# A change to a kernel

A Trainium2 kernel in Tile. Each change is traced through the code before it is run; then its result is given, and at the end why.

## The inputs

From the reference program:

~~~python
kernel_name = 'mk_flamingo_gated_d1_seqx_r2_8d81c7'
~~~

The reference program's inputs, by name, type and shape:

~~~text
x: float32 [8, 512, 512]
ctx_1024: float32 [8, 512, 512]
mask_BxS2_ik0: int32 [8, 512]
g_xattn: float32 [1]
g_ffn: float32 [1]
L0_xattn_gamma: float32 [512]
L0_xattn_ctx_gamma: float32 [512]
L0_xattn_Wq: float32 [512, 1024]
L0_xattn_Wkv: float32 [512, 128]
L0_xattn_Wout: float32 [1024, 512]
L0_xattn_Wff1: float32 [512, 4096]
L0_xattn_Wff2: float32 [2048, 512]
L0_ffn_slot_query: float32 [1, 16, 512]
L0_ffn_d_Wq: float32 [512, 512]
L0_ffn_d_Wk: float32 [512, 512]
L0_ffn_d_Wv: float32 [512, 512]
L0_ffn_d_Wo: float32 [512, 512]
L0_ffn_d_bq: float32 [512]
L0_ffn_d_bk: float32 [512]
L0_ffn_d_bv: float32 [512]
L0_ffn_d_bo: float32 [512]
L0_ffn_c_Wq: float32 [512, 512]
L0_ffn_c_Wk: float32 [512, 512]
L0_ffn_c_Wv: float32 [512, 512]
L0_ffn_c_Wo: float32 [512, 512]
L0_ffn_c_bq: float32 [512]
L0_ffn_c_bk: float32 [512]
L0_ffn_c_bv: float32 [512]
L0_ffn_c_bo: float32 [512]
L0_ffn_e_ln_g: float32 [16, 512]
L0_ffn_e_ln_b: float32 [16, 512]
L0_ffn_e_W1: float32 [16, 512, 2048]
L0_ffn_e_b1: float32 [16, 2048]
L0_ffn_e_Wg: float32 [16, 512, 2048]
L0_ffn_e_bg: float32 [16, 2048]
L0_ffn_e_W2: float32 [16, 2048, 512]
L0_ffn_e_b2: float32 [16, 512]
~~~

## The kernel

This version passes the check below. Parts that the changes do not touch are left out, as marked.

~~~python
import math
from contextlib import ExitStack
import concourse.bass as bass
import concourse.tile as tile
from concourse import mybir
from concourse.masks import make_identity
from concourse._compat import with_exitstack
F32 = mybir.dt.float32
I32 = mybir.dt.int32
AF = mybir.ActivationFunctionType
ALU = mybir.AluOpType
AX = mybir.AxisListType
PSUM = bass.MemoryType.PSUM
P = 128
B, N, D = 8, 512, 512
NT = N // P
ND = D // P
XH, XD = 16, 64
XSCALE = XD ** -0.5
NHP = XH * XD // P
FF = 2048
NFC = FF // P
FH, FD = 16, 32
FSCALE = 1.0 / math.sqrt(FD)
NS = 16
NE = 16
EPS = 1e-5
MASKED = -1e38
LARGE = 3e38
# ... lines 30 to 39 left out
):
    nc = tc.nc
    def rows(w):
        return w.rearrange("(c p) f -> p c f", p=P)
    const = ctx.enter_context(tc.tile_pool(name="const", bufs=1))
    resident = ctx.enter_context(tc.tile_pool(name="resident", bufs=1))
    xall = resident.tile([P, B, NT, D], F32, name="xall")
    def load_tokens(b):
        nc.sync.dma_start(xall[:, b], x[b].rearrange("(t p) d -> p t d", p=P))
    load_tokens(0)
    ident = const.tile([P, P], F32, name="ident")
    make_identity(nc, ident)
    neg_half = const.tile([P, B * NT], F32, name="neg_half")
    nc.gpsimd.memset(neg_half, -0.5)
    ones = const.tile([1, P], F32, name="ones")
    nc.gpsimd.memset(ones, 1.0)
    gates = const.tile([P, 2], F32, name="gates")
# ... lines 57 to 59 left out
    tg_x, tg_f = gates[:, 0:1], gates[:, 1:2]
    vectors = [gamma, ctx_gamma, d_bq, d_bk, d_bv, c_bq, c_bk, c_bv]
    vec_rows = const.tile([4 * len(vectors), P], F32, name="vec_rows")
    for i, v in enumerate(vectors):
        nc.gpsimd.dma_start(vec_rows[4 * i : 4 * i + 4, :], v.rearrange("(g p) -> g p", p=P))
    vec = const.tile([P, 4 * len(vectors)], F32, name="vec")
    gammaT, ctx_gammaT, dbqT, dbkT, dbvT, cbqT, cbkT, cbvT = (
        vec[:, 4 * i : 4 * i + 4] for i in range(len(vectors))
    )
    mv1 = const.tile([P, B * NT, 2], F32, name="mv1")
    rs1 = const.tile([P, B * NT], F32, name="rs1")
    mv2 = const.tile([P, B * NT, 2], F32, name="mv2")
    rs2 = const.tile([P, B * NT], F32, name="rs2")
    mvy = const.tile([P, B * NT, 2], F32, name="mvy")
    rsy = const.tile([P, B * NT], F32, name="rsy")
    qt = const.tile([P, ND, FH * NS], F32, name="qt")
    bk_rows = const.tile([P, 2], F32, name="bk_rows")
    def col(t, k, n=1):
        return t[:, k : k + n]
    def stats(pool, srcs, mv, rs):
        n = len(srcs)
        st = pool.tile([P, NT, 6], F32, tag="bn", name="bn")
        for i, s in enumerate(srcs):
            nc.vector.bn_stats(st[:, i, :], s)
            nc.vector.bn_aggr(mv[:, i, :], st[:, i, :])
        ve = pool.tile([P, NT], F32, tag="ve", name="ve")
        nc.vector.tensor_scalar(ve[:, :n], mv[:, :, 1], EPS, None, ALU.add)
        nc.gpsimd.tensor_tensor(rs, ve[:, :n], neg_half[:, :n], ALU.pow)
    def normed(dst, src, mean, rstd):
        nc.vector.tensor_scalar(dst, src, mean, rstd, ALU.subtract, ALU.mult)
    def wide(v, *shape):
        for _ in shape:
            v = v.unsqueeze(len(v.shape))
        return v.to_broadcast([v.shape[0], v.shape[1], *shape])
    with ExitStack() as sa:
        aw = sa.enter_context(tc.tile_pool(name="aw", bufs=1))
        a1 = sa.enter_context(tc.tile_pool(name="a1", bufs=1))
        a2 = sa.enter_context(tc.tile_pool(name="a2", bufs=2))
        pp = sa.enter_context(tc.tile_pool(name="pp", bufs=8))
        sm = sa.enter_context(tc.tile_pool(name="sm", bufs=8))
        ps = sa.enter_context(tc.tile_pool(name="ps_a", bufs=2, space=PSUM))
        wkk = aw.tile([P, ND, 2, XD], F32, name="wkk")
        wv = aw.tile([P, ND, XD], F32, name="wv")
        wq = aw.tile([P, ND, XH * XD], F32, name="wq")
        wo = aw.tile([P, NHP, D], F32, name="wo")
        def load_context(b):
            cn = a1.tile([P, NT, D], F32, tag="cn", name=f"cn_{b}")
            nc.sync.dma_start(cn, context[b].rearrange("(t p) d -> p t d", p=P))
            mi = a1.tile([P, N], I32, tag="mi", name=f"mi_{b}")
            nc.sync.dma_start(mi, mask[b].partition_broadcast(P))
            return cn, mi
        def prep_norms(b, loaded):
            cn, mi = loaded
            k = b * NT
            mvc = sm.tile([P, NT, 2], F32, tag="mvc", name=f"mvc_{b}")
            rsc = sm.tile([P, NT], F32, tag="rsc", name=f"rsc_{b}")
            stats(sm, [cn[:, t] for t in range(NT)], mvc, rsc)
            stats(sm, [xall[:, b, t] for t in range(NT)], mv1[:, k : k + NT], rs1[:, k : k + NT])
            xn = a1.tile([P, NT, D], F32, tag="xn", name=f"xn_{b}")
            for t in range(NT):
                normed(cn[:, t], cn[:, t], mvc[:, t, 0:1], col(rsc, t))
                normed(xn[:, t], xall[:, b, t], mv1[:, k + t, 0:1], col(rs1, k + t))
            stats(sm, [xn[:, t] for t in range(NT)], mv2[:, k : k + NT], rs2[:, k : k + NT])
            for t in range(NT):
                normed(xn[:, t], xn[:, t], mv2[:, k + t, 0:1], col(rs2, k + t))
            bias = a2.tile([P, N], F32, tag="bias", name=f"bias_{b}")
            some = sm.tile([P, 1], F32, tag="some", name=f"some_{b}")
            some_r = sm.tile([P, 1], F32, tag="some_r", name=f"some_r_{b}")
            nc.vector.tensor_scalar(bias, mi, 0.0, None, ALU.not_equal, ALU.max, accum_out=some)
            nc.vector.reciprocal(some_r, some)
            nc.vector.tensor_mul(some, some, some_r)
            nc.vector.tensor_scalar(bias, bias, 1.0, -MASKED, ALU.subtract, ALU.mult)
            nc.vector.tensor_scalar(bias, bias, some, None, ALU.mult)
            return cn, xn, bias
        def transposed(dst, src, t, scale):
            tp = ps.tile([P, ND, P], F32, tag="mm", name="tp")
            for c in range(ND):
                nc.tensor.transpose(tp[:, c, :], src[:, t, c * P : (c + 1) * P], ident)
            nc.vector.tensor_tensor(dst[:, :, t * P : (t + 1) * P], tp, wide(scale, P), ALU.mult)
        def prep_kv(b, cn):
            cT = a1.tile([P, ND, N], F32, tag="cT", name=f"cT_{b}")
            for t in range(NT):
                transposed(cT, cn, t, ctx_gammaT)
            kT = a2.tile([P, N], F32, tag="kT", name=f"kT_{b}")
            kp = ps.tile([P, N], F32, tag="mm", name=f"kp_{b}")
            for c in range(ND):
                nc.tensor.matmul(
                    kp, lhsT=wkk[:, c].rearrange("p k d -> p (k d)"), rhs=cT[:, c, :],
                    start=(c == 0), stop=(c == ND - 1),
                )
            nc.scalar.copy(kT, kp)
            v = a2.tile([P, NT, XD], F32, tag="v", name=f"v_{b}")
            vp = ps.tile([P, NT, XD], F32, tag="mm", name=f"vp_{b}")
            for t in range(NT):
                for c in range(ND):
                    nc.tensor.matmul(
                        vp[:, t, :], lhsT=cT[:, c, t * P : (t + 1) * P], rhs=wv[:, c, :],
                        start=(c == 0), stop=(c == ND - 1),
                    )
            nc.scalar.copy(v, vp)
            return kT, v
        def prep_x(b, xn):
            xnT = a1.tile([P, ND, N], F32, tag="xnT", name=f"xnT_{b}")
            for t in range(NT):
                transposed(xnT, xn, t, gammaT)
            return xnT
        def queries(b, xnT):
            qT = a1.tile([P, NHP, N], F32, tag="qT", name=f"qT_{b}")
            for hp in range(NHP):
                qp = ps.tile([P, N], F32, tag="mm", name=f"qp_{b}_{hp}")
                for c in range(ND):
                    nc.tensor.matmul(
                        qp, lhsT=wq[:, c, hp * P : (hp + 1) * P], rhs=xnT[:, c, :],
                        start=(c == 0), stop=(c == ND - 1),
                    )
                if hp % 2:
                    nc.scalar.copy(qT[:, hp, :], qp)
                else:
                    nc.vector.tensor_copy(qT[:, hp, :], qp)
            return qT
        def attend(b, h, qT, kT, bias):
            probs = []
            r0 = XD * (h % 2)
            for t in range(NT):
                sp = ps.tile([P, N], F32, tag="sim", name=f"sim_{b}_{h}_{t}")
                nc.tensor.matmul(
                    sp, lhsT=qT[r0 : r0 + XD, h // 2, t * P : (t + 1) * P],
                    rhs=kT[r0 : r0 + XD, :], start=True, stop=True,
                )
                pr = pp.tile([P, N], F32, tag="pr", name=f"pr_{b}_{h}_{t}")
                nmx = sm.tile([P, 1], F32, tag="nmx", name="nmx")
                den = sm.tile([P, 1], F32, tag="den", name="den")
                nc.vector.tensor_tensor_reduce(
                    pr, sp, bias, -XSCALE, LARGE, ALU.add, ALU.min, nmx
                )
                nc.scalar.activation(pr, pr, AF.Exp, bias=nmx, scale=-1.0, accum_out=den)
                rden = sm.tile([P, 1], F32, tag="rden", name="rden")
                nc.vector.reciprocal(rden, den)
                nc.gpsimd.tensor_scalar(pr, pr, rden, None, ALU.mult)
                probs.append(pr)
            return probs
        def turn(b, h, probs):
            pT = a2.tile([P, NT, N], F32, tag="pT", name=f"pT_{b}_{h}")
            for t in range(NT):
                tp = ps.tile([P, NT, P], F32, tag="turn", name="turn")
                for j in range(NT):
                    nc.tensor.transpose(tp[:, j, :], probs[t][:, j * P : (j + 1) * P], ident)
                if t % 2:
                    nc.scalar.copy(pT[:, :, t * P : (t + 1) * P], tp)
                else:
                    nc.vector.tensor_copy(pT[:, :, t * P : (t + 1) * P], tp)
            return pT
        def weigh(b, h, pT, v, qT, av):
            r0 = XD * (h % 2)
            if h % 2 == 0:
                av = ps.tile([P, N], F32, tag="av", name=f"av_{b}_{h}")
            for j in range(NT):
                nc.tensor.matmul(
                    av[r0 : r0 + XD, :], lhsT=v[:, j, :], rhs=pT[:, j, :],
                    start=(j == 0), stop=(j == NT - 1),
                )
            if h % 2:
                nc.scalar.copy(qT[:, h // 2, :], av)
            return av
        def add_out(b, oT):
            for t in range(NT):
                op = ps.tile([P, D], F32, tag="mm", name=f"op_{b}_{t}")
                for hp in range(NHP):
                    nc.tensor.matmul(
                        op, lhsT=oT[:, hp, t * P : (t + 1) * P], rhs=wo[:, hp, :],
                        start=(hp == 0), stop=(hp == NHP - 1),
                    )
                nc.vector.scalar_tensor_tensor(
                    xall[:, b, t], op, tg_x, xall[:, b, t], ALU.mult, ALU.add
                )
        def carried_queries():
            dwq = a2.tile([P, ND, D], F32, tag="pT", name="dwq")
            dwk = a2.tile([P, ND, D], F32, tag="pT", name="dwk")
            nc.sync.dma_start(dwq, rows(d_Wq))
            nc.sync.dma_start(dwk, rows(d_Wk))
            sq = pp.tile([NS, D], F32, tag="pr", name="sq")
            nc.sync.dma_start(sq, slot_query[0])
            sqT = pp.tile([P, ND, NS], F32, tag="pr", name="sqT")
            tp = ps.tile([P, ND, NS], F32, tag="turn", name="sq_tp")
            for c in range(ND):
                nc.tensor.transpose(tp[:, c, :], sq[:, c * P : (c + 1) * P], ident[:NS, :NS])
            nc.vector.tensor_copy(sqT, tp)
            qp = ps.tile([P, 4, NS], F32, tag="turn", name="sq_qp")
            for g in range(4):
                for c in range(ND):
                    nc.tensor.matmul(
                        qp[:, g, :], lhsT=dwq[:, c, g * P : (g + 1) * P], rhs=sqT[:, c, :],
                        start=(c == 0), stop=(c == ND - 1),
                    )
            bdq = pp.tile([P, 4, 4, NS], F32, tag="pr", name="bdq")
            nc.vector.memset(bdq, 0.0)
            for r in range(4):
                s = slice(FD * r, FD * r + FD)
                nc.vector.tensor_tensor(bdq[s, :, r, :], qp[s], wide(dbqT[s], NS), ALU.add)
            wkT = [pp.tile([P, D], F32, tag="pr", name=f"wkT_{g}") for g in range(4)]
            for g in range(4):
                tp = ps.tile([P, ND, P], F32, tag="turn", name=f"wk_tp_{g}")
                for c in range(ND):
                    nc.tensor.transpose(tp[:, c, :], dwk[:, c, g * P : (g + 1) * P], ident)
                nc.scalar.copy(wkT[g], tp.rearrange("p c f -> p (c f)"))
            for c2 in range(2):
                tp = ps.tile([P, 2, FH * NS], F32, tag="turn", name=f"qt_{c2}")
                for i in range(2):
                    c = 2 * c2 + i
                    for g in range(4):
                        nc.tensor.matmul(
                            tp[:, i, g * 64 : (g + 1) * 64], lhsT=wkT[g][:, c * P : (c + 1) * P],
                            rhs=bdq[:, g].rearrange("p r s -> p (r s)"), start=True, stop=True,
                        )
                nc.vector.tensor_copy(qt[:, 2 * c2 : 2 * c2 + 2, :], tp)
            tp = ps.tile([P, 2], F32, tag="turn", name="bk_tp")
            for g in range(4):
                r0 = 64 * (g % 2)
                nc.tensor.matmul(
                    tp[r0 : r0 + 64, g // 2 : g // 2 + 1],
                    lhsT=bdq[:, g].rearrange("p r s -> p (r s)"), rhs=dbkT[:, g : g + 1],
                    start=True, stop=True,
                )
            nc.vector.tensor_copy(bk_rows, tp)
        loaded = load_context(0)
        for k in range(2):
            nc.gpsimd.dma_start(wkk[:, :, k, :], rows(Wkv[:, 0:XD]))
        nc.gpsimd.dma_start(wv, rows(Wkv[:, XD : 2 * XD]))
        nc.sync.dma_start(wq, rows(Wq))
        nc.sync.dma_start(wo, rows(Wout))
        vp = ps.tile([P, 4 * len(vectors)], F32, tag="mm", name="vec_p")
        nc.tensor.transpose(vp, vec_rows, ident[: 4 * len(vectors), : 4 * len(vectors)])
        nc.vector.tensor_copy(vec, vp)
        cn, xn, bias = prep_norms(0, loaded)
        carried_queries()
        for b in range(1, B):
            load_tokens(b)
        kT, v = prep_kv(0, cn)
        xnT = prep_x(0, xn)
        for b in range(B):
            qT = queries(b, xnT)
            nxt = None
            probs, pTs, av = {}, {}, None
            for h in range(XH + 2):
                if h < XH:
                    probs[h] = attend(b, h, qT, kT, bias)
                if 0 <= h - 1 < XH:
                    pTs[h - 1] = turn(b, h - 1, probs.pop(h - 1))
                if 0 <= h - 2 < XH:
                    av = weigh(b, h - 2, pTs.pop(h - 2), v, qT, av)
                if b + 1 < B:
                    if h == 1:
                        loaded = load_context(b + 1)
                    if h == 3:
                        ncn, nxn, nbias = prep_norms(b + 1, loaded)
                    if h == 10:
                        nxt = prep_kv(b + 1, ncn)
                    if h == 12:
                        xnT = prep_x(b + 1, nxn)
            add_out(b, qT)
            if b + 1 < B:
                (kT, v), bias = nxt, nbias
    with ExitStack() as sb:
        bw = sb.enter_context(tc.tile_pool(name="bw", bufs=1))
        b2 = sb.enter_context(tc.tile_pool(name="b2", bufs=2))
        b3 = sb.enter_context(tc.tile_pool(name="b3", bufs=3))
        ps = sb.enter_context(tc.tile_pool(name="ps_b", bufs=3, space=PSUM))
        ps1 = sb.enter_context(tc.tile_pool(name="ps_b1", bufs=1, space=PSUM))
        NW = 4
        WC = FF // NW
        w1a, w1g, w2 = [], [], []
        def prep(b):
            k = b * NT
            xnT = b2.tile([P, ND, N], F32, tag="xnT", name=f"xnTb_{b}")
            for t in range(NT):
                xt = b3.tile([P, D], F32, tag="xt", name=f"xt_{b}_{t}")
                nc.sync.dma_start(xt, x[b, t * P : (t + 1) * P, :])
                normed(xt, xt, mv1[:, k + t, 0:1], col(rs1, k + t))
                normed(xt, xt, mv2[:, k + t, 0:1], col(rs2, k + t))
                tp = ps1.tile([P, ND, P], F32, tag="tp", name=f"tpb_{b}_{t}")
                for c in range(ND):
                    nc.tensor.transpose(tp[:, c, :], xt[:, c * P : (c + 1) * P], ident)
                nc.vector.tensor_tensor(
                    xnT[:, :, t * P : (t + 1) * P], tp, wide(gammaT, P), ALU.mult
                )
                yield xnT
        def hidden(b, fc, xnT):
            k, f0 = fc // NW, (fc % NW) * P
            gp = ps.tile([P, N], F32, tag="ag", name=f"gp_{b}_{fc}")
            ap = ps.tile([P, N], F32, tag="ag", name=f"ap_{b}_{fc}")
# ... lines 350 to 355 left out
            sg = b3.tile([P, N], F32, tag="sg", name=f"sg_{b}_{fc}")
# ... lines 357 to 359 left out
        def project(fc, gT, acc):
            for t in range(NT):
                nc.tensor.matmul(
                    acc[t], lhsT=gT[:, t * P : (t + 1) * P], rhs=w2[fc // NW][:, fc % NW, :],
                    start=(fc == 0), stop=(fc == NFC - 1),
                )
        preparing = prep(0)
        first = next(preparing)
        for k in range(NW):
            w1g.append(bw.tile([P, ND, WC], F32, name=f"w1g_{k}"))
            nc.sync.dma_start(w1g[k], rows(Wff1[:, FF + k * WC : FF + (k + 1) * WC]))
            w1a.append(bw.tile([P, ND, WC], F32, name=f"w1a_{k}"))
# ... lines 372 to 375 left out
            w2.append(bw.tile([P, NW, D], F32, name=f"w2_{k}"))
            nc.sync.dma_start(w2[k], rows(Wff2[k * WC : (k + 1) * WC, :]))
        xnT = first
        behind = None
        def settle(b, fc, gT, acc):
            project(fc, gT, acc)
            if fc == NFC - 1:
                for t in range(NT):
                    nc.vector.scalar_tensor_tensor(
                        xall[:, b, t], acc[t], tg_x, xall[:, b, t], ALU.mult, ALU.add
                    )
        for b in range(B):
            acc = [
                ps1.tile([P, D], F32, tag=f"acc{t}", name=f"acc_{b}_{t}") for t in range(NT)
# ... lines 390 to 401 left out
    RING = 5
    ring_scope = ExitStack()
    ring = ring_scope.enter_context(tc.tile_pool(name="ring", bufs=RING, side="right"))
# ... lines 405 to 414 left out
    def fetch():
        if not pieces:
            return
        kind, e, i = piece = pieces.pop(0)
        t = ring.tile([P, 4, 512], F32, tag="piece", name=f"{kind}_{e}_{i}")
        if kind == "w2":
            nc.sync.dma_start(t, rows(e_W2[e, i * 512 : (i + 1) * 512, :]))
        else:
            w = e_W1 if kind == "w1" else e_Wg
            nc.sync.dma_start(t.rearrange("p q f -> p (q f)"), w[e, i * P : (i + 1) * P, :])
        pieces_in[piece] = t
    def norm_tokens(pool, b):
        y = pool.tile([P, NT, D], F32, tag="y", name=f"y_{b}")
        for t in range(NT):
            normed(y[:, t], xall[:, b, t], mvy[:, b * NT + t, 0:1], col(rsy, b * NT + t))
        return y
    def turn_tokens(pool, psum, b, y):
        yT = pool.tile([P, ND, N], F32, tag="yT", name=f"yT_{b}")
        for t in range(NT):
            tp = psum.tile([P, ND, P], F32, tag="tp", name=f"ytp_{b}_{t}")
            for c in range(ND):
                nc.tensor.transpose(tp[:, c, :], y[:, t, c * P : (c + 1) * P], ident)
            if t % 2:
                nc.scalar.copy(yT[:, :, t * P : (t + 1) * P], tp)
            else:
                nc.vector.tensor_copy(yT[:, :, t * P : (t + 1) * P], tp)
        return yT
    slots = ctx.enter_context(tc.tile_pool(name="slots", bufs=1))
    o = slots.tile([P, D], F32, name="o")
    def by_slot(a):
        return a.unsqueeze(1).to_broadcast([NS, B, D])
    with ExitStack() as sc:
        c1 = sc.enter_context(tc.tile_pool(name="c1", bufs=1))
        c2 = sc.enter_context(tc.tile_pool(name="c2", bufs=2))
        c4 = sc.enter_context(tc.tile_pool(name="c4", bufs=4))
        ps = sc.enter_context(tc.tile_pool(name="ps_c", bufs=2, space=PSUM))
        dwv = c1.tile([P, ND, D], F32, name="dwv")
        nc.sync.dma_start(dwv, rows(d_Wv))
        dwo = c1.tile([P, 4, D], F32, name="dwo")
        nc.sync.dma_start(dwo, rows(d_Wo))
        sqb = c1.tile([P, D], F32, name="sqb")
        nc.sync.dma_start(sqb, by_slot(slot_query[0]))
        dbo = c1.tile([P, D], F32, name="dbo")
        nc.sync.dma_start(dbo, d_bo.partition_broadcast(P))
        nc.gpsimd.tensor_tensor(sqb, sqb, dbo, ALU.add)
        for _ in range(RING):
            fetch()
        pooled = c1.tile([P, ND, FH, NS, B], F32, name="pooled")
        def slot_scores(b):
# ... lines 464 to 470 left out
            for m in range(2):
                sp = ps.tile([P, N], F32, tag="sc", name=f"ssc_{b}_{m}")
# ... lines 473 to 477 left out
                pr = c4.tile([P, N], F32, tag="pr", name=f"spr_{b}_{m}")
                mx = c4.tile([P, 1], F32, tag="mx", name="smx")
                den = c4.tile([P, 1], F32, tag="den", name="sden")
                rden = c4.tile([P, 1], F32, tag="rden", name="srden")
# ... lines 482 to 490 left out
        def slot_pool(b, y, probs):
            pT = c2.tile([P, NT, FH * NS], F32, tag="pT", name=f"spT_{b}")
            for m in range(2):
                tp = ps.tile([P, NT, P], F32, tag="tp", name=f"stp_{b}_{m}")
# ... lines 495 to 497 left out
            for half in range(2):
                pl = ps.tile([P, 2, FH, NS], F32, tag="pl", name=f"pl_{b}_{half}")
# ... lines 500 to 517 left out
        mp = ps.tile([P, 4, P], F32, tag="sc", name="mp")
# ... lines 519 to 527 left out
        mT = c1.tile([P, 4, P], F32, name="mT")
        nc.vector.tensor_tensor(mT, mp, wide(dbvT, P), ALU.add)
        op = ps.tile([P, D], F32, tag="sc", name="o_p")
# ... lines 531 to 535 left out
    cw = ctx.enter_context(tc.tile_pool(name="cw", bufs=1))
    with ExitStack() as se:
        e1 = se.enter_context(tc.tile_pool(name="e1", bufs=1))
        e2 = se.enter_context(tc.tile_pool(name="e2", bufs=2))
        ps = se.enter_context(tc.tile_pool(name="ps_e", bufs=2, space=PSUM))
        ps1 = se.enter_context(tc.tile_pool(name="ps_e1", bufs=1, space=PSUM))
        lng = e1.tile([P, D], F32, name="lng")
        nc.gpsimd.dma_start(lng, by_slot(e_ln_g))
        lnb = e1.tile([P, D], F32, name="lnb")
        nc.gpsimd.dma_start(lnb, by_slot(e_ln_b))
        b2b = e1.tile([P, D], F32, name="b2b")
        nc.gpsimd.dma_start(b2b, by_slot(e_b2))
        mvo = e1.tile([P, 1, 2], F32, name="mvo")
        rso = e1.tile([P, 1], F32, name="rso")
        stats(e1, [o], mvo, rso)
        hs = e1.tile([P, D], F32, name="hs")
# ... lines 552 to 555 left out
        hT = e1.tile([P, ND, P], F32, name="hT")
        tp = ps1.tile([P, ND, P], F32, tag="tp", name="h_tp")
# ... lines 558 to 560 left out
        held = [e1.tile([P, 4, 4, 32], F32, name=f"held_{j}") for j in range(4)]
        for j in range(4):
            nc.vector.memset(held[j], 0.0)
        def expert_in(e):
            g0 = 32 * (e // 4)
            act = []
            for nm, bvec in (("w1", e_b1), ("wg", e_bg)):
                bt = e2.tile([P, 512], F32, tag=f"b_{nm}", name=f"b_{nm}_{e}")
# ... lines 569 to 572 left out
                act.append((ps.tile([P, 512], F32, tag=nm, name=f"p_{nm}_{e}"), bt))
# ... lines 574 to 588 left out
        def expert_out(e, t, yq):
            j = e % 4
            if j == 0:
                yq = ps.tile([P, D], F32, tag="yq", name=f"yq_{e}")
            tp = ps1.tile([P, 4, 4, 32], F32, tag="tp", name=f"t_tp_{e}")
# ... lines 594 to 611 left out
        cwq, cwk, cwv, cwo = (
            cw.tile([P, ND, D], F32, name=f"cw{n}") for n in ("q", "k", "v", "o")
        )
        cbo = cw.tile([P, D], F32, name="cbo")
# ... lines 616 to 626 left out
    with ExitStack() as sd:
        d1 = sd.enter_context(tc.tile_pool(name="d1", bufs=1))
        d2 = sd.enter_context(tc.tile_pool(name="d2", bufs=2))
        d3 = sd.enter_context(tc.tile_pool(name="d3", bufs=3))
        ps = sd.enter_context(tc.tile_pool(name="ps_d", bufs=2, space=PSUM))
        nc.vector.tensor_scalar(cbo, cbo, tg_f, None, ALU.mult)
        wqT = d1.tile([P, 4, D], F32, name="wqT")
        for g in range(4):
            tp = ps.tile([P, ND, P], F32, tag="tp", name=f"wq_tp_{g}")
# ... lines 636 to 638 left out
        oT = d1.tile([P, ND, P], F32, name="oT")
        tp = ps.tile([P, ND, P], F32, tag="tp", name="o_tp")
# ... lines 641 to 644 left out
        for nm, w, bias in (("k", cwk, cbkT), ("v", cwv, cbvT)):
            kp = ps.tile([P, 4, NS, B], F32, tag="mm", name=f"{nm}_p")
# ... lines 647 to 652 left out
            bd = d1.tile([P, 4, B, 4, NS], F32, name=f"bd_{nm}")
# ... lines 654 to 663 left out
        def slot_side(b):
            kt = d2.tile([P, ND, FH * NS], F32, tag="kt", name=f"kt_{b}")
            for half in range(2):
                kp = ps.tile([P, 2, FH * NS], F32, tag="mm", name=f"ktp_{b}_{half}")
# ... lines 668 to 675 left out
            br = d2.tile([1, FH * NS], F32, tag="br", name=f"br_{b}")
            bp = ps.tile([1, FH * NS], F32, tag="mm", name=f"br_p_{b}")
# ... lines 678 to 683 left out
            vt = d2.tile([P, 2, D], F32, tag="vt", name=f"vt_{b}")
            for m in range(2):
                vp = ps.tile([P, D], F32, tag="mm", name=f"vtp_{b}_{m}")
# ... lines 687 to 695 left out
        def token_scores(b, t, yT, kt, br):
            sp = ps.tile([P, FH, NS], F32, tag="sc", name=f"sc_{b}_{t}")
# ... lines 698 to 704 left out
            mx = d3.tile([P, FH], F32, tag="mx", name="mx")
            den = d3.tile([P, FH], F32, tag="den", name="den_d")
            rden = d3.tile([P, FH], F32, tag="rden", name="rden_d")
            pr = d3.tile([P, FH, NS], F32, tag="pr", name=f"pr_{b}_{t}")
# ... lines 709 to 716 left out
        def token_out(b, t, pr, vt):
            prf = pr.rearrange("p h s -> p (h s)")
            tp = ps.tile([P, 2, P], F32, tag="tp", name=f"ptp_{b}_{t}")
            for m in range(2):
                nc.tensor.transpose(tp[:, m, :], prf[:, m * P : (m + 1) * P], ident)
            pT = d3.tile([P, 2, P], F32, tag="pT", name=f"pT_{b}_{t}")
            nc.scalar.copy(pT, tp)
            op = ps.tile([P, D], F32, tag="out", name=f"out_{b}_{t}")
# ... lines 725 to 751 left out
_INS = [
# ... lines 753 to 762 left out
_OUTS = [((B, N, D), "float32")]
def kernel(**inputs):
# ... lines 765 to 771 left out
    for name in _INS:
        a = _np.ascontiguousarray(inputs[name])
        arrays[f"in_{name}_dram"] = a
        args.append(
            nc.dram_tensor(
# ... lines 777 to 779 left out
    for i, (shape, dtype) in enumerate(_OUTS):
        dt = _mybir.dt.from_np(_np.dtype(dtype))
        args.append(nc.dram_tensor(f"out_{i}_dram", shape, dt, kind="ExternalOutput").ap())
# ... lines 783 to 787 left out
~~~

## The check

Each version is built for the chip and then run in the instruction-level simulator with its race detector on. The run must end, and the outputs must be finite and agree with the reference within bounds. A version can fail by a data race, a semaphore race, a deadlock, NaN or inf, wrong values, a read of memory that it has not written, or a refusal by the build. The simulator fills memory that was never written with NaN and refuses most reads of bytes that still belong to an earlier tile. Tile gives a tile its slot at its first write; tiles of one tag take their slots in the order in which the code first writes them, while other ready work may be reordered; a deadlock over slots is found when the kernel is built. The race detector takes semaphore waits and drains, with what follows from them, as order. Queue order serves between TensorE's matmuls and transposes, except in the row-tile case below; on another engine it does not order a compute instruction's write after an earlier compute instruction's read, whatever the distance. It also counts as data races, when nothing orders them, two engines on one PSUM bank and 32-partition quadrant, reads included; two matmuls from different row tiles of one tiling mode into one bank and quadrant; and two Pool instructions in which different Q7 cores both read or both write the same 16 partitions, the cores being counted from each operand's start partition. A wait on an engine's compute instruction covers its earlier compute instructions. Most reads of SBUF or PSUM bytes last written under another tensor's name are refused, padding included.

## Change 1, to the kernel above

~~~diff
--- before.py
+++ after.py
@@ -68,8 +68,6 @@
     )
     mv1 = const.tile([P, B * NT, 2], F32, name="mv1")
     rs1 = const.tile([P, B * NT], F32, name="rs1")
-    mv2 = const.tile([P, B * NT, 2], F32, name="mv2")
-    rs2 = const.tile([P, B * NT], F32, name="rs2")
     mvy = const.tile([P, B * NT, 2], F32, name="mvy")
     rsy = const.tile([P, B * NT], F32, name="rsy")
     qt = const.tile([P, ND, FH * NS], F32, name="qt")
@@ -85,43 +83,57 @@
         ve = pool.tile([P, NT], F32, tag="ve", name="ve")
         nc.vector.tensor_scalar(ve[:, :n], mv[:, :, 1], EPS, None, ALU.add)
         nc.gpsimd.tensor_tensor(rs, ve[:, :n], neg_half[:, :n], ALU.pow)
+    def twice_stats(pool, srcs, mv, rs):
+        n = len(srcs)
+        st = pool.tile([P, NT, 6], F32, tag="bn", name="bn")
+        for i, s in enumerate(srcs):
+            nc.vector.bn_stats(st[:, i, :], s)
+            nc.vector.bn_aggr(mv[:, i, :], st[:, i, :])
+        ve = pool.tile([P, NT], F32, tag="ve", name="ve")
+        nc.vector.tensor_scalar(ve[:, :n], mv[:, :, 1], 1.0 + EPS, EPS * EPS, ALU.mult, ALU.add)
+        nc.gpsimd.tensor_tensor(rs, ve[:, :n], neg_half[:, :n], ALU.pow)
     def normed(dst, src, mean, rstd):
         nc.vector.tensor_scalar(dst, src, mean, rstd, ALU.subtract, ALU.mult)
     def wide(v, *shape):
         for _ in shape:
             v = v.unsqueeze(len(v.shape))
         return v.to_broadcast([v.shape[0], v.shape[1], *shape])
-    with ExitStack() as sa:
+    with ExitStack() as sa, tc.manual_schedule(engines={mybir.EngineType.PE}):
         aw = sa.enter_context(tc.tile_pool(name="aw", bufs=1))
         a1 = sa.enter_context(tc.tile_pool(name="a1", bufs=1))
         a2 = sa.enter_context(tc.tile_pool(name="a2", bufs=2))
+        a3 = sa.enter_context(tc.tile_pool(name="a3", bufs=3))
         pp = sa.enter_context(tc.tile_pool(name="pp", bufs=8))
+        op_ = sa.enter_context(tc.tile_pool(name="op", bufs=10))
         sm = sa.enter_context(tc.tile_pool(name="sm", bufs=8))
-        ps = sa.enter_context(tc.tile_pool(name="ps_a", bufs=2, space=PSUM))
+        ps1 = sa.enter_context(tc.tile_pool(name="ps_a1", bufs=1, space=PSUM))
+        ps2 = sa.enter_context(tc.tile_pool(name="ps_a2", bufs=2, space=PSUM))
+        ps4 = sa.enter_context(tc.tile_pool(name="ps_a4", bufs=4, space=PSUM))
+        wq = aw.tile([P, ND, XH * XD], F32, name="wq")
         wkk = aw.tile([P, ND, 2, XD], F32, name="wkk")
         wv = aw.tile([P, ND, XD], F32, name="wv")
-        wq = aw.tile([P, ND, XH * XD], F32, name="wq")
         wo = aw.tile([P, NHP, D], F32, name="wo")
+        H2 = N // 2
+        SLOTS = 2 * NHP
         def load_context(b):
             cn = a1.tile([P, NT, D], F32, tag="cn", name=f"cn_{b}")
             nc.sync.dma_start(cn, context[b].rearrange("(t p) d -> p t d", p=P))
-            mi = a1.tile([P, N], I32, tag="mi", name=f"mi_{b}")
+            return cn
+        def load_mask(b):
+            mi = pp.tile([P, N], I32, tag="pr", name=f"mi_{b}")
             nc.sync.dma_start(mi, mask[b].partition_broadcast(P))
-            return cn, mi
-        def prep_norms(b, loaded):
-            cn, mi = loaded
-            k = b * NT
+            return mi
+        def context_stats(b, cn):
             mvc = sm.tile([P, NT, 2], F32, tag="mvc", name=f"mvc_{b}")
             rsc = sm.tile([P, NT], F32, tag="rsc", name=f"rsc_{b}")
             stats(sm, [cn[:, t] for t in range(NT)], mvc, rsc)
-            stats(sm, [xall[:, b, t] for t in range(NT)], mv1[:, k : k + NT], rs1[:, k : k + NT])
-            xn = a1.tile([P, NT, D], F32, tag="xn", name=f"xn_{b}")
-            for t in range(NT):
-                normed(cn[:, t], cn[:, t], mvc[:, t, 0:1], col(rsc, t))
-                normed(xn[:, t], xall[:, b, t], mv1[:, k + t, 0:1], col(rs1, k + t))
-            stats(sm, [xn[:, t] for t in range(NT)], mv2[:, k : k + NT], rs2[:, k : k + NT])
-            for t in range(NT):
-                normed(xn[:, t], xn[:, t], mv2[:, k + t, 0:1], col(rs2, k + t))
+            return mvc, rsc
+        def token_stats(b):
+            k = b * NT
+            twice_stats(
+                sm, [xall[:, b, t] for t in range(NT)], mv1[:, k : k + NT], rs1[:, k : k + NT]
+            )
+        def make_bias(b, mi):
             bias = a2.tile([P, N], F32, tag="bias", name=f"bias_{b}")
             some = sm.tile([P, 1], F32, tag="some", name=f"some_{b}")
             some_r = sm.tile([P, 1], F32, tag="some_r", name=f"some_r_{b}")
@@ -130,26 +142,25 @@
             nc.vector.tensor_mul(some, some, some_r)
             nc.vector.tensor_scalar(bias, bias, 1.0, -MASKED, ALU.subtract, ALU.mult)
             nc.vector.tensor_scalar(bias, bias, some, None, ALU.mult)
-            return cn, xn, bias
+            return bias
         def transposed(dst, src, t, scale):
-            tp = ps.tile([P, ND, P], F32, tag="mm", name="tp")
-            for c in range(ND):
-                nc.tensor.transpose(tp[:, c, :], src[:, t, c * P : (c + 1) * P], ident)
+            tp = ps2.tile([P, ND, P], F32, tag="turn", name="tp")
+            for c in range(ND):
+                nc.tensor.transpose(tp[:, c, :], src[:, c * P : (c + 1) * P], ident)
             nc.vector.tensor_tensor(dst[:, :, t * P : (t + 1) * P], tp, wide(scale, P), ALU.mult)
-        def prep_kv(b, cn):
-            cT = a1.tile([P, ND, N], F32, tag="cT", name=f"cT_{b}")
-            for t in range(NT):
-                transposed(cT, cn, t, ctx_gammaT)
+        def keys(b, cT):
             kT = a2.tile([P, N], F32, tag="kT", name=f"kT_{b}")
-            kp = ps.tile([P, N], F32, tag="mm", name=f"kp_{b}")
+            kp = ps1.tile([P, N], F32, tag="mm", name=f"kp_{b}")
             for c in range(ND):
                 nc.tensor.matmul(
                     kp, lhsT=wkk[:, c].rearrange("p k d -> p (k d)"), rhs=cT[:, c, :],
                     start=(c == 0), stop=(c == ND - 1),
                 )
             nc.scalar.copy(kT, kp)
+            return kT
+        def values(b, cT):
             v = a2.tile([P, NT, XD], F32, tag="v", name=f"v_{b}")
-            vp = ps.tile([P, NT, XD], F32, tag="mm", name=f"vp_{b}")
+            vp = ps1.tile([P, NT, XD], F32, tag="mm", name=f"vp_{b}")
             for t in range(NT):
                 for c in range(ND):
                     nc.tensor.matmul(
@@ -157,36 +168,38 @@
                         start=(c == 0), stop=(c == ND - 1),
                     )
             nc.scalar.copy(v, vp)
-            return kT, v
-        def prep_x(b, xn):
+            return v
+        def turn_x(b):
             xnT = a1.tile([P, ND, N], F32, tag="xnT", name=f"xnT_{b}")
             for t in range(NT):
+                k = b * NT + t
+                xn = a3.tile([P, D], F32, tag="xn", name=f"xn_{b}_{t}")
+                normed(xn, xall[:, b, t], mv1[:, k, 0:1], col(rs1, k))
                 transposed(xnT, xn, t, gammaT)
             return xnT
-        def queries(b, xnT):
-            qT = a1.tile([P, NHP, N], F32, tag="qT", name=f"qT_{b}")
-            for hp in range(NHP):
-                qp = ps.tile([P, N], F32, tag="mm", name=f"qp_{b}_{hp}")
-                for c in range(ND):
-                    nc.tensor.matmul(
-                        qp, lhsT=wq[:, c, hp * P : (hp + 1) * P], rhs=xnT[:, c, :],
-                        start=(c == 0), stop=(c == ND - 1),
-                    )
-                if hp % 2:
-                    nc.scalar.copy(qT[:, hp, :], qp)
-                else:
-                    nc.vector.tensor_copy(qT[:, hp, :], qp)
-            return qT
-        def attend(b, h, qT, kT, bias):
-            probs = []
-            r0 = XD * (h % 2)
-            for t in range(NT):
-                sp = ps.tile([P, N], F32, tag="sim", name=f"sim_{b}_{h}_{t}")
+        def queries(b, hp, xnT):
+            q = a2.tile([P, N], F32, tag="q", name=f"q_{b}_{hp}")
+            qp = ps1.tile([P, N], F32, tag="mm", name=f"qp_{b}_{hp}")
+            for c in range(ND):
                 nc.tensor.matmul(
-                    sp, lhsT=qT[r0 : r0 + XD, h // 2, t * P : (t + 1) * P],
-                    rhs=kT[r0 : r0 + XD, :], start=True, stop=True,
-                )
-                pr = pp.tile([P, N], F32, tag="pr", name=f"pr_{b}_{h}_{t}")
+                    qp, lhsT=wq[:, c, hp * P : (hp + 1) * P], rhs=xnT[:, c, :],
+                    start=(c == 0), stop=(c == ND - 1),
+                )
+            nc.scalar.copy(q, qp)
+            return q
+        def scores(b, i, q, kT, bias):
+            sps = {}
+            for t in (0, 1):
+                for e in (0, 1):
+                    r = slice(XD * e, XD * e + XD)
+                    sps[t, e] = ps4.tile([P, N], F32, tag="sim", name=f"sim_{b}_{i}_{t}_{e}")
+                    q0 = (i % 2) * H2 + t * P
+                    nc.tensor.matmul(
+                        sps[t, e], lhsT=q[r, q0 : q0 + P], rhs=kT[r, :], start=True, stop=True
+                    )
+            probs = {}
+            for key, sp in sps.items():
+                pr = pp.tile([P, N], F32, tag="pr", name=f"pr_{b}_{i}_{key[0]}_{key[1]}")
                 nmx = sm.tile([P, 1], F32, tag="nmx", name="nmx")
                 den = sm.tile([P, 1], F32, tag="den", name="den")
                 nc.vector.tensor_tensor_reduce(
@@ -196,74 +209,76 @@
                 rden = sm.tile([P, 1], F32, tag="rden", name="rden")
                 nc.vector.reciprocal(rden, den)
                 nc.gpsimd.tensor_scalar(pr, pr, rden, None, ALU.mult)
-                probs.append(pr)
+                probs[key] = pr
             return probs
-        def turn(b, h, probs):
-            pT = a2.tile([P, NT, N], F32, tag="pT", name=f"pT_{b}_{h}")
-            for t in range(NT):
-                tp = ps.tile([P, NT, P], F32, tag="turn", name="turn")
+        def turn(b, i, probs):
+            pT = a2.tile([P, 2, NT, H2], F32, tag="pT", name=f"pT_{b}_{i}")
+            for (t, e), pr in probs.items():
+                tp = ps2.tile([P, NT, P], F32, tag="turn", name="turn")
                 for j in range(NT):
-                    nc.tensor.transpose(tp[:, j, :], probs[t][:, j * P : (j + 1) * P], ident)
-                if t % 2:
-                    nc.scalar.copy(pT[:, :, t * P : (t + 1) * P], tp)
+                    nc.tensor.transpose(tp[:, j, :], pr[:, j * P : (j + 1) * P], ident)
+                if e:
+                    nc.scalar.copy(pT[:, e, :, t * P : (t + 1) * P], tp)
                 else:
-                    nc.vector.tensor_copy(pT[:, :, t * P : (t + 1) * P], tp)
+                    nc.vector.tensor_copy(pT[:, e, :, t * P : (t + 1) * P], tp)
             return pT
-        def weigh(b, h, pT, v, qT, av):
-            r0 = XD * (h % 2)
-            if h % 2 == 0:
-                av = ps.tile([P, N], F32, tag="av", name=f"av_{b}_{h}")
+        def weigh(b, i, pT, v, o2):
+            av = ps1.tile([P, H2], F32, tag="av", name=f"av_{b}_{i}")
             for j in range(NT):
+                for e in (0, 1):
+                    nc.tensor.matmul(
+                        av[XD * e : XD * e + XD, :], lhsT=v[:, j, :], rhs=pT[:, e, j, :],
+                        start=(j == 0), stop=(j == NT - 1),
+                    )
+            nc.scalar.copy(o2[:, (i % 2) * H2 : (i % 2) * H2 + H2], av)
+        def add_out(b, t, oT):
+            op = ps1.tile([P, D], F32, tag="mm", name=f"op_{b}_{t}")
+            for hp in range(NHP):
                 nc.tensor.matmul(
-                    av[r0 : r0 + XD, :], lhsT=v[:, j, :], rhs=pT[:, j, :],
-                    start=(j == 0), stop=(j == NT - 1),
-                )
-            if h % 2:
-                nc.scalar.copy(qT[:, h // 2, :], av)
-            return av
-        def add_out(b, oT):
-            for t in range(NT):
-                op = ps.tile([P, D], F32, tag="mm", name=f"op_{b}_{t}")
-                for hp in range(NHP):
-                    nc.tensor.matmul(
-                        op, lhsT=oT[:, hp, t * P : (t + 1) * P], rhs=wo[:, hp, :],
-                        start=(hp == 0), stop=(hp == NHP - 1),
-                    )
-                nc.vector.scalar_tensor_tensor(
-                    xall[:, b, t], op, tg_x, xall[:, b, t], ALU.mult, ALU.add
-                )
+                    op, lhsT=oT[hp][:, t * P : (t + 1) * P], rhs=wo[:, hp, :],
+                    start=(hp == 0), stop=(hp == NHP - 1),
+                )
+            nc.vector.scalar_tensor_tensor(
+                xall[:, b, t], op, tg_x, xall[:, b, t], ALU.mult, ALU.add
+            )
         def carried_queries():
-            dwq = a2.tile([P, ND, D], F32, tag="pT", name="dwq")
-            dwk = a2.tile([P, ND, D], F32, tag="pT", name="dwk")
+            dwq = a1.tile([P, ND, D], F32, tag="cn", name="dwq")
+            dwk = a1.tile([P, ND, D], F32, tag="cT", name="dwk")
             nc.sync.dma_start(dwq, rows(d_Wq))
             nc.sync.dma_start(dwk, rows(d_Wk))
-            sq = pp.tile([NS, D], F32, tag="pr", name="sq")
+            sq = a3.tile([NS, D], F32, tag="xn", name="sq")
             nc.sync.dma_start(sq, slot_query[0])
-            sqT = pp.tile([P, ND, NS], F32, tag="pr", name="sqT")
-            tp = ps.tile([P, ND, NS], F32, tag="turn", name="sq_tp")
+            yield
+            sqT = a3.tile([P, ND, NS], F32, tag="xn", name="sqT")
+            tp = ps1.tile([P, ND, NS], F32, tag="mm", name="sq_tp")
             for c in range(ND):
                 nc.tensor.transpose(tp[:, c, :], sq[:, c * P : (c + 1) * P], ident[:NS, :NS])
             nc.vector.tensor_copy(sqT, tp)
-            qp = ps.tile([P, 4, NS], F32, tag="turn", name="sq_qp")
+            yield
+            qp = ps1.tile([P, 4, NS], F32, tag="mm", name="sq_qp")
             for g in range(4):
                 for c in range(ND):
                     nc.tensor.matmul(
                         qp[:, g, :], lhsT=dwq[:, c, g * P : (g + 1) * P], rhs=sqT[:, c, :],
                         start=(c == 0), stop=(c == ND - 1),
                     )
-            bdq = pp.tile([P, 4, 4, NS], F32, tag="pr", name="bdq")
+            bdq = a3.tile([P, 4, 4, NS], F32, tag="xn", name="bdq")
             nc.vector.memset(bdq, 0.0)
             for r in range(4):
                 s = slice(FD * r, FD * r + FD)
                 nc.vector.tensor_tensor(bdq[s, :, r, :], qp[s], wide(dbqT[s], NS), ALU.add)
-            wkT = [pp.tile([P, D], F32, tag="pr", name=f"wkT_{g}") for g in range(4)]
+            yield
+            wkT = []
             for g in range(4):
-                tp = ps.tile([P, ND, P], F32, tag="turn", name=f"wk_tp_{g}")
+                w = a1.tile([P, D], F32, tag=f"wkT{g}", name=f"wkT_{g}")
+                tp = ps1.tile([P, ND, P], F32, tag="mm", name=f"wk_tp_{g}")
                 for c in range(ND):
                     nc.tensor.transpose(tp[:, c, :], dwk[:, c, g * P : (g + 1) * P], ident)
-                nc.scalar.copy(wkT[g], tp.rearrange("p c f -> p (c f)"))
+                nc.scalar.copy(w, tp.rearrange("p c f -> p (c f)"))
+                wkT.append(w)
+                yield
             for c2 in range(2):
-                tp = ps.tile([P, 2, FH * NS], F32, tag="turn", name=f"qt_{c2}")
+                tp = ps1.tile([P, 2, FH * NS], F32, tag="mm", name=f"qt_{c2}")
                 for i in range(2):
                     c = 2 * c2 + i
                     for g in range(4):
@@ -272,7 +287,8 @@
                             rhs=bdq[:, g].rearrange("p r s -> p (r s)"), start=True, stop=True,
                         )
                 nc.vector.tensor_copy(qt[:, 2 * c2 : 2 * c2 + 2, :], tp)
-            tp = ps.tile([P, 2], F32, tag="turn", name="bk_tp")
+                yield
+            tp = ps1.tile([P, 2], F32, tag="mm", name="bk_tp")
             for g in range(4):
                 r0 = 64 * (g % 2)
                 nc.tensor.matmul(
@@ -281,44 +297,100 @@
                     start=True, stop=True,
                 )
             nc.vector.tensor_copy(bk_rows, tp)
-        loaded = load_context(0)
+            yield
+        cn = load_context(0)
         for k in range(2):
             nc.gpsimd.dma_start(wkk[:, :, k, :], rows(Wkv[:, 0:XD]))
         nc.gpsimd.dma_start(wv, rows(Wkv[:, XD : 2 * XD]))
+        mi = load_mask(0)
         nc.sync.dma_start(wq, rows(Wq))
-        nc.sync.dma_start(wo, rows(Wout))
-        vp = ps.tile([P, 4 * len(vectors)], F32, tag="mm", name="vec_p")
+        vp = ps1.tile([P, 4 * len(vectors)], F32, tag="mm", name="vec_p")
         nc.tensor.transpose(vp, vec_rows, ident[: 4 * len(vectors), : 4 * len(vectors)])
         nc.vector.tensor_copy(vec, vp)
-        cn, xn, bias = prep_norms(0, loaded)
-        carried_queries()
+        token_stats(0)
+        mvc, rsc = context_stats(0, cn)
+        cT = a1.tile([P, ND, N], F32, tag="cT", name="cT_0")
+        for t in range(NT):
+            normed(cn[:, t], cn[:, t], mvc[:, t, 0:1], col(rsc, t))
+            transposed(cT, cn[:, t], t, ctx_gammaT)
+        bias = make_bias(0, mi)
+        kT, v = keys(0, cT), values(0, cT)
+        xnT = turn_x(0)
+        q = queries(0, 0, xnT)
+        nc.sync.dma_start(wo, rows(Wout))
         for b in range(1, B):
             load_tokens(b)
-        kT, v = prep_kv(0, cn)
-        xnT = prep_x(0, xn)
-        for b in range(B):
-            qT = queries(b, xnT)
-            nxt = None
-            probs, pTs, av = {}, {}, None
-            for h in range(XH + 2):
-                if h < XH:
-                    probs[h] = attend(b, h, qT, kT, bias)
-                if 0 <= h - 1 < XH:
-                    pTs[h - 1] = turn(b, h - 1, probs.pop(h - 1))
-                if 0 <= h - 2 < XH:
-                    av = weigh(b, h - 2, pTs.pop(h - 2), v, qT, av)
+        nxt = {}
+        last_out = None
+        oT = None
+        scored, turned = None, None
+        carried = None
+        for g in range(B * SLOTS + 2):
+            b, i = divmod(g, SLOTS)
+            if turned is not None:
+                weighed = (turned[0], turned[1], turned[2], turned[3], turned[4])
+            else:
+                weighed = None
+            turning = scored
+            scored = None
+            if b < B:
+                if i == 0 and b > 0:
+                    kT, v, bias = nxt["kT"], nxt["v"], nxt["bias"]
+                if i == 0:
+                    own = []
+                if i % 2 == 0:
+                    if i or b:
+                        q = q_next
+                    own.append(op_.tile([P, N], F32, tag="o", name=f"o_{b}_{i // 2}"))
+                probs = scores(b, i, q, kT, bias)
+                scored = (b, i, probs, v, own)
+            if weighed is not None:
+                wb, wi, pT, wv_, wown = weighed
+                weigh(wb, wi, pT, wv_, wown[wi // 2])
+                if wi == SLOTS - 1:
+                    last_out = (wb, wown)
+            if b < B:
+                if i == 0 and b + 1 < B:
+                    cn = load_context(b + 1)
+                if b > 0 and 2 <= i <= 5:
+                    add_out(last_out[0], i - 2, last_out[1])
+                if i % 2 == 1 and i < SLOTS - 1:
+                    q_next = queries(b, i // 2 + 1, xnT)
                 if b + 1 < B:
-                    if h == 1:
-                        loaded = load_context(b + 1)
-                    if h == 3:
-                        ncn, nxn, nbias = prep_norms(b + 1, loaded)
-                    if h == 10:
-                        nxt = prep_kv(b + 1, ncn)
-                    if h == 12:
-                        xnT = prep_x(b + 1, nxn)
-            add_out(b, qT)
-            if b + 1 < B:
-                (kT, v), bias = nxt, nbias
+                    if i == 3:
+                        mvc, rsc = context_stats(b + 1, cn)
+                    if i in (4, 5):
+                        for t in (2 * (i - 4), 2 * (i - 4) + 1):
+                            normed(cn[:, t], cn[:, t], mvc[:, t, 0:1], col(rsc, t))
+                    if i == 6:
+                        cT = a1.tile([P, ND, N], F32, tag="cT", name=f"cT_{b + 1}")
+                        mi = load_mask(b + 1)
+                        token_stats(b + 1)
+                    if 6 <= i <= 9:
+                        transposed(cT, cn[:, i - 6], i - 6, ctx_gammaT)
+                    if i == 9:
+                        nxt["bias"] = make_bias(b + 1, mi)
+                    if i == 10:
+                        nxt["kT"] = keys(b + 1, cT)
+                    if i == 12:
+                        nxt["v"] = values(b + 1, cT)
+                    if i == 14:
+                        xnT = turn_x(b + 1)
+                    if i == 15:
+                        q_next = queries(b + 1, 0, xnT)
+                else:
+                    if i == 2:
+                        carried = carried_queries()
+                    if carried is not None and i >= 2:
+                        next(carried, None)
+            turned = None
+            if turning is not None:
+                tb, ti, probs, tv, town = turning
+                turned = (tb, ti, turn(tb, ti, probs), tv, town)
+        for _ in carried:
+            pass
+        for t in range(NT):
+            add_out(last_out[0], t, last_out[1])
     with ExitStack() as sb:
         bw = sb.enter_context(tc.tile_pool(name="bw", bufs=1))
         b2 = sb.enter_context(tc.tile_pool(name="b2", bufs=2))
@@ -335,7 +407,6 @@
                 xt = b3.tile([P, D], F32, tag="xt", name=f"xt_{b}_{t}")
                 nc.sync.dma_start(xt, x[b, t * P : (t + 1) * P, :])
                 normed(xt, xt, mv1[:, k + t, 0:1], col(rs1, k + t))
-                normed(xt, xt, mv2[:, k + t, 0:1], col(rs2, k + t))
                 tp = ps1.tile([P, ND, P], F32, tag="tp", name=f"tpb_{b}_{t}")
                 for c in range(ND):
                     nc.tensor.transpose(tp[:, c, :], xt[:, c * P : (c + 1) * P], ident)
~~~

### Trace

1. Hunks in order.
- `const` loses `mv2` (256 B) and `rs2` (128 B).
- `twice_stats` is new: it folds both normalisations into `mv1`/`rs1`.
- Phase A opens under `tc.manual_schedule(engines={mybir.EngineType.PE})`. It adds pools `a3` (3 bufs) and `op` (10 bufs), and PSUM pools of 1, 2 and 4 bufs. `mi` moves into tag `pr`.
- `prep_norms` splits into `context_stats`, `token_stats` and `make_bias`; `prep_kv` into `keys` and `values`; `turn_x` uses `xn` tiles of one row block.
- `queries` produces one head pair in tag `q`; `scores`, `turn` and `weigh` work on half the tokens and two heads; `add_out` takes one t.
- `carried_queries` becomes a generator using tags `cn`, `cT`, `xn`, `wkT0..3` and `mm`.
- The driver is a flat loop of `B * SLOTS + 2` = 130 trips.
- `prep` in phase B drops the second `normed`.

2. Algebra of `twice_stats`. The first rstd is (v+e)^-1/2. The variance after it is v/(v+e), and the second rstd is (v/(v+e)+e)^-1/2. The product is (v + e(v+e))^-1/2 = (v(1+e)+e²)^-1/2. The line `1.0 + EPS, EPS * EPS, ALU.mult, ALU.add` computes that. The second mean is zero. Phase B reloads `x` and applies `mv1`, `rs1` once, which matches. No printed line still names `mv2` or `rs2`.

3. Are token statistics taken before `xall` is changed? `token_stats(b + 1)` runs at i=6 and `turn_x(b + 1)` at i=14 of batch b. `add_out` for batch b+1 comes no earlier than i=2 of batch b+2. The reads come first, and Tile tracks the later write against them.

4. PSUM. `ps1` has tags `mm` and `av`, 2 banks; `ps2` has `turn`, 2 banks; `ps4` has `sim`, 4 banks. The total is 8 of 8.
In `scores`, e=0 contracts partitions 0-63 and e=1 contracts 64-127, which are different row tiles. Each `sps[t, e]` has its own bank, and four slots in a fixed order keep each slot with one e.
In `weigh`, e=0 writes partitions 0-63 and e=1 writes 64-127 of one bank, interleaved over j. Both contract 128 rows, so they share a row tile. The Trainium skill's PSUM page says `first_mm` clears only the quadrants written, so the e=1 start does not clear the e=0 bits. Closed.

5. Loop by hand.
- g=0: `q` is the one made before the loop; `scores(0,0)`; no weigh; `turned` stays None.
- g=1: `scores(0,1)`, `queries(0,1)`, `turn(0,0)`.
- g=2: `q = q_next`, `scores(0,2)`, `weigh(0,0)` into `wown[0]`, `turn(0,1)`.
- g=15: `queries(1,0)` reads `xnT_1` made at i=14, after `queries(0,7)` at i=13.
- g=17: `weigh(0,15)` sets `last_out`; trips i=2..5 then add out t=0..3.
- g=128 weighs (7,14) and turns (7,15); g=129 weighs (7,15). The final `add_out` loop follows. Indices close.

6. Can fixed PE order meet a slot cycle?
Tag `pr` has 8 slots. `scores(g)` needs four while four of g-1 are held until `turn(g-1)`, later in the same trip. At i=7, `mi` holds one, so the fourth `pr` waits on `turn(6)`. PE work between them is `sim` matmuls, `weigh`, a query and a `transposed`; none needs `pr(7)`. The `sim` banks of trip 8 need `pr(7)`, which `turn(6)` has by then released.
Tag `pT`: `turn(g-1)` takes the slot of `weigh(g-3)`, earlier on PE.
Tag `o` has 10 slots: 8 of batch b, plus pairs 0 and 1 of b+1 written at i=2 and i=4. Pair 2 is written at i=6, after `add_out` at i=5. Exactly ten suffice.
Tags `q`, `xnT`, `cT` and `cn` each have their last reader earlier in PE program order; the last reader of an `mm` tile is a ScalarE or VectorE instruction that needs only earlier PE work. No cycle.

7. `carried_queries` starts at b=7, i=2, with 14 `next` calls for 10 yields. `dwq` takes the slot of `cn_7`, last read at i=9 of b=6. `dwk` takes `cT_7`'s, last read by `values` at i=12 of b=6. `sq`, `sqT` and `bdq` take the three `xn` slots after `turn_x(7)`. `bdq` is memset before partial writes. Closed.

8. Space, in bytes per partition, all pools of phase A being open together.
- `resident`: `xall` 8·4·512·4 = 65,536.
- `aw`: 16,384 + 2,048 + 1,024 + 16,384 = 35,840.
- `a1`: `cn`, `cT`, `xnT` at 8,192 each, `wkT0..3` at 2,048 each: 32,768.
- `a2`, doubled: `bias` 4,096, `kT` 4,096, `v` 2,048, `q` 4,096, `pT` 16,384: 30,720.
- `a3`: 6,144. `pp`: 16,384. `op`: 20,480.
These sum to 207,872.

9. Small pools. `const`: `ident` 512, `neg_half` 128, `ones` 512, `gates` 8, `vec_rows` 512, `vec` 128, `mv1` 256, `rs1` 128, `mvy` 256, `rsy` 128, `qt` 4,096, `bk_rows` 8: 6,672 before padding. `sm`: 8 bufs of 96 for `bn` and about 32 for each of eight padded tags, about 2,816. The total is about 217,360.

10. Does that fit? The Trainium skill's SBUF page gives 224 KiB active less 16 KiB of DMA-descriptor scratch, about 208 KiB usable: 212,992. Then 207,872 leaves 5,120, and `const` alone needs 6,672. The excess is about 4.4 KB, and remains even with no padding.

11. Cross-check against the version before the change: `xall` 65,536, `aw` 35,840, `a1` 51,200 (with `qT` 16,384, `xn` 8,192, `mi` 2,048), `a2` 26,624, `pp` 16,384, small pools about 9,900. That is about 205,500, below 212,992, so the limit agrees with that version passing. The change trades `qT`, `xn` and `mi` (26,624) for `op`, `wkT`, `q` and `a3` (38,912), a net growth of about 12 KB. Nothing lets two of these pools share bytes: all are entered on `ctx` or `sa` and open together, and tags in one pool have separate slots.

12. Left-out lines include parts of `kernel` that make the core object; whether they shrink the scratch is not visible. Parts of `hidden`, `slot_scores` and the other phases are untouched.

13. Weighing. Numerics, ordering, banks and slots close. The one fault found is the phase A footprint, some 4.4 KB above the stated usable size; it is met at build, before anything runs, and on every schedule. The residual doubt is whether the build's limit is that figure. The forecast is a build refusal for lack of SBUF.

Verdict before the run: the build refuses it (chance of passing: 30 in 100).

### Result

The version was refused by the build.

~~~text
ValueError: Not enough space for pool "op" with 20 kb per partition, max_allocated=0 in MemoryType.SB. There was 18.28125 kb per partition left
  Pool allocated at kernel.py:107
  line 855, in kernel: flamingo_block(tc, *args)
~~~

## Trying a fix

Steps 8 to 10 found this fault. The message's 18.28125 kb left is 18,720 bytes against 20,480 for "op", and `sm` still needs 2,816, so 4,576 must go. Putting the `wkT` parts in dead `dwq`'s slot, tag `cn`, frees 8,192 without cutting pipeline buffers.

~~~diff
--- before.py
+++ after.py
@@ -270,6 +270,7 @@
             yield
             wkT = []
+            wkT_all = a1.tile([P, ND, D], F32, tag="cn", name="wkT_all")
             for g in range(4):
-                w = a1.tile([P, D], F32, tag=f"wkT{g}", name=f"wkT_{g}")
+                w = wkT_all[:, g]
                 tp = ps1.tile([P, ND, P], F32, tag="mm", name=f"wk_tp_{g}")
                 for c in range(ND):
~~~

`a1` falls to 24,576 bytes, so `op` and `sm` fit with about 3,616 bytes to spare. `wkT_all` waits only for the `sq_qp` matmuls, the last readers of `dwq` and earlier in the fixed TensorE order, so no slot cycle arises; each part is written whole before its read. The remaining risk is a fault that the build never reached: the fixed order against tags `pr` and `mm`, or a later race. A pass is more likely than not. Chance of passing: 77 in 100.

The patched version passed the check.

The run confirms that phase A's pools now fit, and that the rest of the change passes; the patched version was not run on a chip. The patch cures the fault, because the footprint itself shrinks. It gives up separate storage: the copies into `wkT_all` now wait for the last reads of `dwq`, which TensorE's fixed order already places before the transposes. No part of the change is undone.

## Why change 1 failed

The deciding rule is in the message: a pool must fit in what the open pools leave, and the SBUF skill page's usable size sets the whole. Before the change the `wkT` tiles borrowed slots of tag `pr`, which attention in the same phase uses anyway, and there was no ten-buffer pool for the outputs, so the scope stayed under the limit.

On a chip. The build refuses this version, so no program exists and nothing reaches a chip.

The trace in hindsight. Steps 8 to 10 decided it, and they hold on a recount. The message names "op" because `sm` is entered later, so its shortfall of 1,760 bytes leaves out the 2,816 of `sm`; together they are 4,576, within 208 bytes of the trace's total excess of 4,368. It settles step 12's doubt about the scratch: the usable size is near 212,832 if the printed `const` tiles are all there are, and left-out ones could account for the small difference from 212,992. The trace named no second fault, and the patched version's pass shows none.

To carry over. When a change adds or enlarges pools or tags in a scope, add up per partition every pool open together, in entry order with bufs times tile bytes, against about 208 KiB, including tags used only once by a setup routine.
